# A change to a kernel

A Trainium2 kernel in raw Bass. Each change is traced through the code before it is run; then its result is given, and at the end why.

## The inputs

From the reference program:

~~~python
kernel_name = 'mk_xattn_ffn_d1_seqx_r8_d5d75f'
~~~

The reference program's inputs, by name, type and shape:

~~~text
x: float32 [8, 56, 128]
ctx_1024: float32 [8, 1500, 128]
L0_xattn_Wq: float32 [128, 1024]
L0_xattn_Wk: float32 [128, 1024]
L0_xattn_Wv: float32 [128, 1024]
L0_xattn_Wo: float32 [1024, 128]
L0_ffn_phi_w: float32 [2048, 128]
L0_ffn_phi_b: float32 [2048]
L0_ffn_expert_w: float32 [64, 128, 128]
L0_ffn_expert_b: float32 [64, 128]
~~~

## The kernel

This version passes the check below. Parts that the changes do not touch are left out, as marked.

~~~python
from contextlib import ExitStack
import concourse.bass as bass
from concourse import mybir
F32 = mybir.dt.float32
F32R = mybir.dt.float32r
ALU = mybir.AluOpType
ACT = mybir.ActivationFunctionType
AX = mybir.AxisListType
def xattn_softmoe_kernel(
    nc: bass.Bass,
    x: bass.AP,
    ctx_1024: bass.AP,
# ... lines 13 to 21 left out
):
    B, T, D = x.shape
    M = ctx_1024.shape[1]
    INNER = Wq.shape[1]
    DH = 64
    HEADS = INNER // DH
# ... lines 28 to 35 left out
    PT = 2 * T
    TOK = B * T
    EPS = 1e-5
    SCALE = DH ** -0.5
    N_EXP, _, H = expert_w.shape
    SLOTS = phi_w.shape[0]
    P_SLOT = SLOTS // N_EXP
    NS = SLOTS // 128
    EPT = 128 // P_SLOT
    NQ = TOK // PT
    LC = SLOTS // 512
# ... lines 47 to 54 left out
    with ExitStack() as ctx:
# ... lines 56 to 65 left out
        neghalf = sb("neghalf", [128, NQ])
        x_sb = sb("x_sb", [PT, NQ, D])
# ... lines 68 to 73 left out
        lnbuf = sb("lnbuf", [PT, NQ, 6])
        lnmv = sb("lnmv", [PT, NQ, 2])
        lnvar = sb("lnvar", [PT, NQ])
        lnrs = sb("lnrs", [PT, NQ])
        place = [(nc.sbuf_base + 63) // 64 * 64]
        def at(name, shape, dt, address):
            return nc.alloc_sbuf_tensor_at(name, shape, dt, offset=address)
# ... lines 81 to 85 left out
        def take(name, shape, dt=F32):
            address = place[0]
            place[0] += (nbytes(shape) + 31) // 32 * 32
            return at(name, shape, dt, address), address
# ... lines 90 to 102 left out
        ctx_th0, t0_at = take("ctx_th0", [D, M], F32R)
# ... lines 104 to 110 left out
        wqk, wqk_at = take("wqk", [D, HEADS, D])
# ... lines 112 to 121 left out
        wq_sb = at("wq_sb", [D, INNER], F32, pT_h_at)
        wk_sb = at("wk_sb", [D, INNER], F32, pT_h_at + KB4)
        wqT = at("wqT", [128, HEADS // 2, D], F32, pT_h_at + 2 * KB4)
        wkT = at("wkT", [128, HEADS // 2, D], F32, pT_h_at + 3 * KB4)
        xn = at("xn", [PT, NQ, D], F32, pT_h_at + 4 * KB4)
        wv_sb = at("wv_sb", [D, INNER], F32, pT_h_at + 3 * TILE)
        wo_sb = at("wo_sb", [128, HEADS // 2, D], F32, pT_h_at + 3 * TILE + KB4)
        wvT = at("wvT", [128, HEADS // 2, D], F32, pT_h_at + 3 * TILE + 2 * KB4)
        KB8 = 8192
        phi_sb = at("phi_sb", [128, NS, D], F32, wqk_at)
        x2n = at("x2n", [PT, NQ, D], F32, qk_raw_at)
        b_raw = at("b_raw", [128, BW], F32, qk_raw_at + 2048)
        logit = [at("logit0", [PT, SLOTS], F32, wqk_at), at("logit1", [PT, SLOTS], F32, t0_at + KB8),
                 at("logit2", [PT, SLOTS], F32, n0_at), at("logit3", [PT, SLOTS], F32, pT_h_at + KB8)]
        disp = [at("disp0", [PT, SLOTS], F32, t0_at), at("disp1", [PT, SLOTS], F32, t0_at + 2 * KB8),
                at("disp2", [PT, SLOTS], F32, pT_h_at), at("disp3", [PT, SLOTS], F32, pT_l_at + 2048)]
        comb = logit
        stats_at = [qk_raw_at + 2048, qk_raw_at + 2816, n0_at + KB8, n0_at + KB8 + 768]
        dmax = [at(f"dmax{q}", [PT, N_EXP], F32, stats_at[q]) for q in range(NQ)]
        dsum = [at(f"dsum{q}", [PT, N_EXP], F32, stats_at[q] + 256) for q in range(NQ)]
        cmax = [at(f"cmax{q}", [PT, P_SLOT], F32, stats_at[q] + 512) for q in range(NQ)]
        csum = [at(f"csum{q}", [PT, P_SLOT], F32, stats_at[q] + 640) for q in range(NQ)]
# ... lines 144 to 151 stand in the diff
        xt_st = at("xt_st", [128, NS, 6], F32, rbc_at)
        xt_mv = at("xt_mv", [128, NS, 2], F32, rbc_at + 384)
        xt_var = at("xt_var", [128, NS], F32, rbc_at + 512)
        xt_rs = at("xt_rs", [128, NS], F32, rbc_at + 576)
        xt_nb = at("xt_nb", [128, NS], F32, rbc_at + 640)
        x_in = sem("x_in")
        wq_in = sem("wq_in")
        wk_in = sem("wk_in")
        wvo_in = sem("wvo_in")
        zeroed = sem("zeroed")
        ident_ready = sem("ident_ready")
# ... lines 163 to 200 left out
        eb_in = sem("eb_in")
# ... lines 202 to 213 left out
        logit_act = sem("logit_act")
        dmax_dve = sem("dmax_dve")
        cmax_dve = sem("cmax_dve")
        dsub_pool = sem("dsub_pool")
        csub_dve = sem("csub_dve")
        csub_pool = sem("csub_pool")
# ... lines 220 to 222 left out
        csum_dve = sem("csum_dve")
        drec_dve = sem("drec_dve")
        crec_dve = sem("crec_dve")
        disp_pool = sem("disp_pool")
        comb_pool = sem("comb_pool")
        comb_dve = sem("comb_dve")
        last_dmax = sem("last_dmax")
        last_dsub = sem("last_dsub")
# ... lines 231 to 233 left out
        last_disp = sem("last_disp")
        xt_pe = sem("xt_pe")
        combT_pe = sem("combT_pe")
        combT_act = sem("combT_act")
        clip_dve = sem("clip_dve")
        stat_dve = sem("stat_dve")
        mv_dve = sem("mv_dve")
        var_dve = sem("var_dve")
        rs_pool = sem("rs_pool")
# ... lines 243 to 254 left out
        x_v = x.rearrange("(q b) t d -> (b t) q d", b=2)
        out_v = out.rearrange("(q b) t d -> (b t) q d", b=2)
        S0, S1, S2, T0, T1, ACC, M0, M1 = range(8)
        def bank(k):
            return [scores[:, 0, :], scores[:, 1, :], scores[:, 2, :], turned[:, 0, :],
                    turned[:, 1, :], acc[:, :], misc[:, 0, :], misc[:, 1, :]][k]
        RING = (T0, T1, S1, S2)
        LOGIT_BANKS = ((M0, M1, M0, M1), (M1, M0, M1, M0), (M0, M1, M1, S1), RING)
        SLOT_BANKS = (S0, ACC, M1, M0)
        def blocks4(ap, w=128):
            return ap[:, 0:4 * w].rearrange("p (h c) -> p h c", h=4)
# ... lines 266 to 275 stand in the diff
            sp.dma_start(x_sb[:, :, :], x_v).then_inc(x_in, 16)
            for k in range(KB):
                chunks = slice(CPB * k, CPB * k + CPB)
                sp.dma_start(ctx_raw[:, chunks, :], ctx_v[0][:, chunks, :]).then_inc(ctx0_in[k], 16)
            def load_ctx(b):
                sp.wait_ge(ctxT_pe, KB * b)
                sp.wait_ge(ctx_nat, b)
                sp.dma_start(ctx_raw[:, :, :], ctx_v[b]).then_inc(ctx_in, 16)
            load_ctx(1)
            with sp.Fori(1, PAIRS) as i:
                load_ctx(2 * i)
# ... lines 287 to 294 left out
            eb_v = expert_b.rearrange("(k n) h -> n k h", n=EPT)
            for n in range(EPT):
                sp.dma_start(eb[n * P_SLOT:(n + 1) * P_SLOT, :, :],
                             eb_v[n].partition_broadcast(P_SLOT)).then_inc(eb_in, 16)
            for part, (q0, q1) in enumerate(PARTS):
                sp.wait_ge(out_dve, part + 1)
                sp.dma_start(out_v[:, q0:q1, :], out_sb[:, q0:q1, :]).then_inc(stored, 16)
            sp.wait_ge(stored, 16 * len(PARTS))
        @block.gpsimd
        def _(pool):
            gp = nc.gpsimd
            gp.memset(ident[:, :], 0.0).then_inc(zeroed, 1)
            gp.memset(zero[:, :], 0.0).then_inc(zeroed, 1)
            gp.memset(neghalf[:, :], -0.5).then_inc(zeroed, 1)
            pool.wait_ge(zeroed, 3)
            gp.affine_select(out=ident[:, :], in_=ident[:, :], compare_op=ALU.not_equal,
# ... lines 311 to 313 left out
            gp.tensor_tensor(pick[:, :], ident[:, 0:BR], ident[:, 32:32 + BR], ALU.add).then_inc(pick_ready, 1)
            def split_ctx(b, a, first=False):
# ... lines 316 to 321 left out
                gp.tensor_tensor(ctx_nh[a][:, :, :].rearrange("p j d -> p (j d)"),
                                 ctx_raw[:, :, :].rearrange("p j d -> p (j d)"),
                                 zero[0:CK, :].broadcast_to([CK, NC * D]), ALU.add).then_inc(nat_hi, 1)
                pool.wait_ge(nat_hi, b + 1)
                gp.tensor_tensor(ctx_nl[a][:, :, :], ctx_raw[:, :, :],
                                 ctx_nh[a][:, :, :].bitcast(F32), ALU.subtract).then_inc(ctx_nat, 1)
            def split_qk(i):
                pool.wait_ge(qk_lo, 4 * (i + 1))
                wait(pool, scores_pe, KB * 2 * NT * i)
                gp.tensor_tensor(qk_h[1][:, :, :].rearrange("p h t -> p (h t)"),
                                 qk_raw[:, :, :].rearrange("p h t -> p (h t)"),
                                 zero[:, :].broadcast_to([D, ROWS]), ALU.add).then_inc(qkb_hi, 1)
                pool.wait_ge(qkb_hi, i + 1)
                gp.tensor_tensor(qk_l[1][:, :, :], qk_raw[:, :, :],
                                 qk_h[1][:, :, :].bitcast(F32), ALU.subtract).then_inc(qkb_lo, 1)
# ... lines 337 to 344 left out
            def root(n, q0, q1):
                pool.wait_ge(ln_var, n + 1)
                gp.tensor_tensor(lnrs[:, q0:q1], lnvar[:, q0:q1], neghalf[0:PT, q0:q1],
                                 ALU.pow).then_inc(ln_rs, 1)
            def by_expert(ap):
                return ap[:, :].rearrange("p (n s) -> p n s", n=N_EXP)
            def dispatch_shift(q):
                pool.wait_ge(dmax_dve, q + 1)
                gp.tensor_tensor(by_expert(disp[q]), by_expert(logit[q]),
                                 dmax[q][:, :].unsqueeze(2).broadcast_to([PT, N_EXP, P_SLOT]),
                                 ALU.subtract).then_inc(dsub_pool, 1)
            def dispatch_scale(q):
                pool.wait_ge(drec_dve, q + 1)
                gp.tensor_tensor(by_expert(disp[q]), by_expert(disp[q]),
# ... lines 359 to 365 stand in the diff
                                 ALU.mult).then_inc(comb_pool, 1)
            split_qk(LAST)
            pool.wait_ge(qkb_lo, PAIRS)
            gp.memset(b_raw[:, :], 0.0).then_inc(bias_zero, 1)
            root(1, 0, 2)
            split_ctx(B - 1, 1)
            pool.wait_ge(bias_in, 32)
            gp.tensor_tensor(b_hl[:, :], b_raw[:, :], zero[:, :].broadcast_to([128, BW]),
                             ALU.add).then_inc(bias_hi, 1)
# ... lines 375 to 400 stand in the diff
            tr = nc.tensor.transpose
            def turn_ctx(b, k, m, first=False):
                if first:
                    pe.wait_ge(ctx0_in[k], 16)
                else:
                    pe.wait_ge(ctx_in, 16 * b)
                for c in range(CPB):
                    last = tr(misc[:, m, CK * c:CK * c + CK], ctx_raw[:, CPB * k + c, :], ident[0:CK, 0:CK])
                last.then_inc(ctxT_pe, 1)
            def make_qk(i, r, m):
                for c in range(4):
# ... lines 412 to 428 left out
            turn_weight(wq_sb, 0, S0)
# ... lines 430 to 432 left out
            for q in range(NQ):
                last = tr(bank(ACC)[:, PT * q:PT * q + PT], xn[:, q, :], ident[0:PT, 0:PT])
# ... lines 435 to 443 left out
            head_products(wqT, wkT, 1, ACC)
# ... lines 445 to 483 left out
            def spread_rden(a, grp, m):
                t0, t1 = GROUPS[grp]
                for t in range(t0, t1):
                    last = tr(misc[:, m, 128 * (t - t0):128 * (t - t0) + 128],
                              rden[:, a * NT + t:a * NT + t + 1].broadcast_to([128, 128]), ident[:, :])
# ... lines 489 to 507 left out
            def logits(q, c):
                o = bank(LOGIT_BANKS[q][c])[0:PT, :]
                mm(o, x2nT[:, PT * q:PT * q + PT], phiT[:, 512 * c:512 * c + 512], start=True, stop=False)
                for e in range(512 // BW):
                    row = 512 // BW * c + e
                    last = mm(o[:, BW * e:BW * e + BW], pick[:, row:row + 1].broadcast_to([128, PT]),
                              b_hl[:, :], start=False, stop=(e == 512 // BW - 1))
                last.then_inc(logit_pe, 1)
            def early(a, t, mid):
                b = B - 2 + a
                at_ = (a, t, mid)
                if at_ == (0, 0, True):
                    pe.wait_ge(rbc_act, 2 * b - 1)
                    pe.wait_ge(y_act, 2)
                    turn_y(0, 2, M0)
                if at_ == (0, 0, False):
# ... lines 524 to 526 left out
                if at_ == (0, 1, True):
                    pe.wait_ge(phi_cp, 1)
                    turn_phi(1, M1)
                if at_ == (0, 2, True):
                    pe.wait_ge(rbc_act, 2 * b)
                    turn_phi(2, M0)
                if at_ == (0, 3, True):
                    pe.wait_ge(phi_cp, 3)
                    turn_phi(3, M0)
                if at_ == (0, 4, True):
                    pe.wait_ge(ctxT_lo, KB * (b + 1) + 1)
                    turn_x2n(1, 0, 2, M1)
                if at_ == (0, 5, True):
# ... lines 540 to 545 left out
                if at_ == (0, 6, True):
                    pe.wait_ge(ctxT_lo, KB * (b + 1) + 3)
                    logits(0, 1)
                if at_ == (1, 0, True):
                    pe.wait_ge(y_act, LAST)
                    logits(0, 2)
                if at_ == (1, 0, False):
                    pe.wait_ge(rbc_act, 2 * b - 1)
                    logits(0, 3)
                if at_ == (1, 1, True):
                    pe.wait_ge(logit_act, 3)
                    turn_y(2, LAST, M0)
                if at_ == (1, 2, True):
                    pe.wait_ge(rbc_act, 2 * b)
                    logits(1, 0)
                if at_ == (1, 2, False):
                    pe.wait_ge(x1_dve, 2)
                    logits(1, 1)
                if at_ == (1, 3, True):
                    pe.wait_ge(logit_act, LC + 1)
                    logits(1, 2)
                if at_ == (1, 3, False):
                    pe.wait_ge(logit_act, LC + 2)
                    logits(1, 3)
                if at_ == (1, 4, True):
                    pe.wait_ge(logit_act, LC + 3)
                    turn_x2n(2, 2, LAST, M1)
                if at_ == (1, 5, True):
                    pe.wait_ge(logit_act, 2 * LC)
                    pe.wait_ge(x2nT_act, 2)
                    logits(2, 0)
                if at_ == (1, 5, False):
                    logits(2, 1)
                if at_ == (1, 6, True):
                    pe.wait_ge(logit_act, 2 * LC + 2)
                    logits(2, 2)
            def half(i, a, first=False, last=False):
                b = i * 2 + a
                ending = isinstance(i, int) and i == LAST
                for t in range(NT):
# ... lines 586 to 600 left out
                    if first:
                        if t == 0:
# ... lines 603 to 607 left out
                            turn_weight(wv_sb, 0, ACC)
# ... lines 609 to 612 left out
                        if t == 1:
                            pe.wait_ge(setup_act, 5)
                            turn_weight(wv_sb, 1, ACC)
                            pe.wait_ge(qk_lo, 2)
                            make_qk(0, 3, 1)
                        if t == 2:
                            pe.wait_ge(setup_dve, 6)
                            head_products(wvT, wo_sb, 0, ACC)
                            pe.wait_ge(qk_lo, 3)
                            head_products(wvT, wo_sb, 2, M0)
                            pe.wait_ge(qk_lo, 4)
                            turn_ctx(1, 0, 1)
                        if t == 3:
                            pe.wait_ge(setup_act, 6)
                            head_products(wvT, wo_sb, 1, ACC)
# ... lines 628 to 636 left out
                    elif t >= 4 and last:
                        share = (b, a, 0, range(4 * t - 16, 4 * t - 12))
                    elif t >= 4:
                        share = (b, a, 0, range(3 * t - 12, 3 * t - 9))
                    elif t == 0 and not first:
# ... lines 642 to 656 left out
                    if t == 1 and not first:
                        pe.wait_ge(rden_dve, b * 2)
                        pe.wait_ge(rbc_act, b * 2 - 1)
                        if ending:
                            pe.wait_ge(*((logit_act, LC) if a else (x1_dve, 1)))
                        spread_rden(1 - a, 1, a)
                    if 2 <= t <= 4 and not last and not first:
# ... lines 664 to 666 left out
                        elif k == 1:
                            wait(pe, rbc_act, b * 2)
                        elif a == 0:
# ... lines 670 to 687 left out
                    if t == 6:
# ... lines 689 to 695 left out
                        elif not last:
                            pe.wait_ge(qk_lo, (i + 1) * 4 + 3)
                        else:
                            pe.wait_ge(logit_act, 2 * LC + 1)
# ... lines 700 to 704 left out
            with pe.Fori(1, LAST) as i:
                half(i, 0)
                half(i, 1)
            half(LAST, 0)
            half(LAST, 1, last=True)
            def slots_in(q, r):
                for k in range(4 * r, 4 * r + 4):
                    last = mm(bank(SLOT_BANKS[r])[:, 128 * (k % 4):128 * (k % 4) + 128],
                              disp[q][:, 128 * k:128 * k + 128], x2n[:, q, :],
                              start=(q == 0 and k % 4 == 0), stop=(q == LAST),
                              skip_group_check=True)
# ... lines 716 to 732 stand in the diff
                                  ident[0:PT, 0:PT])
                    last.then_inc(combT_pe, 1)
            G = B * NT
            turn_probs(G - 1, 1, 0)
            turn_probs(G - 1, 1, 1)
            pe.wait_ge(logit_act, 2 * LC + 3)
            pe.wait_ge(rden_dve, 2 * B)
            spread_rden(1, 1, 1)
            turn_probs(G - 1, 1, 2)
            logits(2, 3)
            context_product(B - 1, 1, 1, range(NC))
            pe.wait_ge(oT_dve, 2 * B)
            project(0)
            project(1).then_inc(y_pe, 1)
            pe.wait_ge(disp_pool, 1)
            slots_in(0, 0)
            pe.wait_ge(y_act, PAIRS)
            turn_y(LAST, NQ, M0)
            slots_in(0, 1)
            pe.wait_ge(rbc_act, 2 * B)
            slots_in(0, 2)
            turn_x2n(3, LAST, NQ, M0)
            pe.wait_ge(x2nT_act, 3)
            pe.wait_ge(logit_act, 3 * LC)
# ... lines 757 to 776 stand in the diff
                last.then_inc(xtT_pe, 1)
            def experts(r):
                pe.wait_ge(xtT_act, r + 1)
                for k in range(4 * r, 4 * r + 4):
                    for e in range(EPT):
                        p = slice(P_SLOT * e, P_SLOT * e + P_SLOT)
                        last = mm(bank(SLOT_BANKS[r])[p, 128 * (k % 4):128 * (k % 4) + 128],
                                  xtT[:, k, p], ew[:, EPT * k + e, :], start=True, stop=True)
# ... lines 785 to 790 stand in the diff
                    last = mm(o, yt[:, k, :], combT[:, k, tokens], start=(k == 0), stop=(k == NS - 1))
                if r == 3:
                    last.then_inc(y2_pe, 1)
            def turn_y2(part):
                pe.wait_ge(y2_act, part + 1)
                q0, q1 = PARTS[part]
                for q in range(q0, q1):
                    last = tr(bank(OUT_BANKS[part])[0:PT, D * (q - q0):D * (q - q0) + D],
# ... lines 799 to 827 stand in the diff
            act.dma_start(wk_sb[:, :], Wk).then_inc(wk_in, 16)
            act.dma_start(wv_sb[:, :], Wv).then_inc(wvo_in, 16)
            act.dma_start(wo_sb[:, :, :], Wo.rearrange("(j p) n -> p j n", p=128)).then_inc(wvo_in, 16)
            act.wait_ge(ln_var, 1)
            nc.scalar.activation(lnvar[:, :], lnvar[:, :], ACT.Sqrt).then_inc(ln_std, 1)
            def copy_out(n, dst, k, scale=None):
                act.wait_ge(setup_pe, n)
                if scale:
                    return nc.scalar.mul(dst, blocks4(bank(k)), scale).then_inc(setup_act, 1)
                return nc.scalar.copy(dst, blocks4(bank(k))).then_inc(setup_act, 1)
            def hi_ctx(b, a, k, m):
# ... lines 839 to 863 left out
                act.wait_ge(y_pe, i + 1)
                nc.scalar.copy(yT[:, bass.ds(i * PT, PT)], misc[:, 0, 0:PT]).then_inc(y_act, 1)
            def copy_phi(n, k):
                act.wait_ge(phi_pe, n + 1)
                nc.scalar.copy(phiT[:, 512 * n:512 * n + 512], bank(k)).then_inc(phi_cp, 1)
            def copy_x2nT(n, q0, q1, k):
                act.wait_ge(x2nT_pe, n)
                nc.scalar.copy(x2nT[:, PT * q0:PT * q1], bank(k)[:, 0:PT * (q1 - q0)]).then_inc(x2nT_act, 1)
            def copy_logits(q, c):
                act.wait_ge(logit_pe, LC * q + c + 1)
                nc.scalar.copy(logit[q][:, 512 * c:512 * c + 512],
# ... lines 875 to 881 stand in the diff
                act.wait_ge(dsub_pool, q + 1)
                nc.scalar.activation(disp[q][:, :], disp[q][:, :], ACT.Exp).then_inc(dexp_act, 1)
            def last_dispatch_exp(c):
                cols = slice(512 * c, 512 * c + 512)
# ... lines 886 to 895 stand in the diff
                if at_ == (0, 0, False):
                    copy_phi(0, M1)
                if at_ == (0, 1, True):
                    copy_phi(1, M1)
                if at_ == (0, 2, True):
                    copy_phi(2, M0)
                if at_ == (0, 3, True):
                    copy_phi(3, M0)
                if at_ == (0, 4, True):
                    copy_x2nT(1, 0, 2, M1)
                if at_ == (0, 5, True):
                    copy_logits(0, 0)
                if at_ == (0, 6, True):
                    copy_logits(0, 1)
                if at_ == (1, 0, True):
                    copy_logits(0, 2)
                if at_ == (1, 0, False):
                    copy_logits(0, 3)
                if at_ == (1, 2, True):
# ... lines 915 to 925 stand in the diff
                    copy_logits(2, 0)
                if at_ == (1, 5, False):
                    copy_logits(2, 1)
                if at_ == (1, 6, True):
                    copy_logits(2, 2)
            def half(i, a, first=False, last=False):
                b = i * 2 + a
                ending = isinstance(i, int) and i == LAST
                for t in range(NT):
                    g = b * NT + t
                    u = (a + t) % 2
# ... lines 937 to 945 left out
                    if first:
                        if t == 0:
                            hi_qk(0, 1, 1)
                            copy_out(8, wqk[:, 8:16:2, :], T0, SCALE)
                            copy_out(10, wvT[:, 0:4, :], ACC)
# ... lines 951 to 953 left out
                        if t == 2:
                            copy_out(12, wvo[:, 0:8:2, :], ACC)
                            hi_ctx(1, 1, 0, 1)
                        if t == 3:
                            copy_out(14, wvo[:, 1:8:2, :], ACC)
# ... lines 959 to 980 left out
            copy_out(6, wqk[:, 0:8:2, :], T1, SCALE)
            hi_qk(0, 0, 0)
            half(0, 0, first=True)
            half(0, 1)
            with act.Fori(1, LAST) as i:
                half(i, 0)
                half(i, 1)
            half(LAST, 0)
            half(LAST, 1, last=True)
            G = B * NT
            hi_probs(G - 1, 1, NT - 1, 0)
# ... lines 992 to 1012 stand in the diff
                    nc.scalar.activation(xt[:, k, :], xt[:, k, :], ACT.Tanh, bias=xt_nb[:, k:k + 1],
                                         scale=xt_rs[:, k:k + 1]).then_inc(tanh_act, 1)
            def copy_xtT(r):
                act.wait_ge(xtT_pe, r + 1)
                nc.scalar.copy(xtT[:, 4 * r:4 * r + 4, :], blocks4(bank(RING[r]))).then_inc(xtT_act, 1)
            def copy_y2(part):
                q0, q1 = PARTS[part]
                act.wait_ge(y2_pe, part + 1)
# ... lines 1021 to 1042 stand in the diff
            def layernorm(n, src, q0, q1):
                for q in range(q0, q1):
                    s = v.bn_stats(lnbuf[:, q, :], src[:, q, :])
                s.then_inc(ln_stat, 1)
                dve.wait_ge(ln_stat, n + 1)
                for q in range(q0, q1):
                    s = v.bn_aggr(lnmv[:, q, :], lnbuf[:, q, :])
                s.then_inc(ln_mv, 1)
                dve.wait_ge(ln_mv, n + 1)
                v.tensor_scalar_add(lnvar[:, q0:q1], lnmv[:, q0:q1, 1], EPS).then_inc(ln_var, 1)
                if n == 0:
                    dve.wait_ge(ln_std, 1)
                    v.reciprocal(lnrs[:, :], lnvar[:, :]).then_inc(ln_rs, 1)
            def layernorm_apply(n, src, dst, q0, q1, done):
# ... lines 1057 to 1059 left out
                for q in range(q0, q1):
                    s = v.tensor_scalar(dst[:, q, :], src[:, q, :], lnmv[:, q, 0:1], lnrs[:, q:q + 1],
                                        ALU.subtract, ALU.mult)
                s.then_inc(done, 1)
            dve.wait_ge(x_in, 16)
            layernorm(0, x_sb, 0, NQ)
            layernorm_apply(0, x_sb, xn, 0, NQ, xn_ready)
            def copy_out(n, dst, k, scale=None):
                dve.wait_ge(setup_pe, n)
                if scale:
                    return v.tensor_scalar(dst, blocks4(bank(k)), scale, None, ALU.mult).then_inc(setup_dve, 1)
                return v.tensor_copy(dst, blocks4(bank(k))).then_inc(setup_dve, 1)
            def lo_ctx(b, a, k, m):
                dve.wait_ge(ctxT_hi, KB * b + (k + 1))
                cols = slice(KW * k, KW * k + KW)
                v.tensor_tensor(ctx_tl[a][:, cols], misc[:, m, 0:KW], ctx_th[a][:, cols].bitcast(F32),
                                ALU.subtract).then_inc(ctxT_lo, 1)
            def lo_qk(i, r, m):
# ... lines 1078 to 1080 left out
                v.tensor_tensor(qk_l[0][:, hs, :], both[:, 0], qk_h[0][:, hs, :].bitcast(F32),
                                ALU.subtract).then_inc(qk_lo, 1)
# ... lines 1083 to 1090 left out
            def lo_probs(g, u, t, k):
                dve.wait_ge(pT_hi, KB * g + (k + 1))
                dst = slice(CPB * k, CPB * k + CPB)
                v.tensor_tensor(pT_l[0:CK, t, dst, :],
                                turned[0:CK, (KB * u + k) % 2, :].rearrange("p (c r) -> p c r", c=CPB),
                                pT_h[0:CK, t, dst, :].bitcast(F32), ALU.subtract).then_inc(pT_lo, 1)
# ... lines 1097 to 1101 left out
            def normalise(n, a, grp):
# ... lines 1103 to 1106 left out
                v.tensor_tensor(oT_cols[:, a, 128 * t0:128 * t1], acc[:, 0:w], rbc[:, 0:w],
                                ALU.mult).then_inc(oT_dve, 1)
# ... lines 1109 to 1112 left out
                                ALU.add).then_inc(x1_dve, 1)
                dve.wait_ge(x1_dve, n)
                layernorm(n, x_sb, q0, q1)
            def by_expert(ap):
                return ap.rearrange("p (n s) -> p n s", s=P_SLOT)
            def by_slot(ap):
                return ap.rearrange("p (n s) -> p s n", s=P_SLOT)
            def dispatch_max(q):
                dve.wait_ge(logit_act, LC * (q + 1))
                v.tensor_reduce(dmax[q][:, :], by_expert(logit[q][:, :]), AX.X, ALU.max).then_inc(dmax_dve, 1)
            def combine_max(q):
                dve.wait_ge(logit_act, LC * (q + 1))
# ... lines 1125 to 1132 stand in the diff
            def dispatch_sum(q):
                dve.wait_ge(dexp_act, q + 1)
                v.tensor_reduce(dsum[q][:, :], by_expert(disp[q][:, :]), AX.X, ALU.add).then_inc(dsum_dve, 1)
                dve.wait_ge(dsum_dve, q + 1)
                v.reciprocal(dsum[q][:, :], dsum[q][:, :]).then_inc(drec_dve, 1)
# ... lines 1138 to 1144 stand in the diff
                cols, experts = slice(512 * c, 512 * c + 512), slice(EPB * c, EPB * c + EPB)
                return (by_expert(logit[LAST][:, cols]), by_expert(disp[LAST][:, cols]),
                        dmax[LAST][:, experts], dsum[LAST][:, experts])
            def last_shift(c):
                lg, dp, mx, _ = last_part(c)
                dve.wait_ge(logit_act, LC * LAST + c + 1)
                v.tensor_reduce(mx, lg, AX.X, ALU.max).then_inc(last_dmax, 1)
                dve.wait_ge(last_dmax, c + 1)
                v.tensor_tensor(dp, lg, mx.unsqueeze(2).broadcast_to([PT, EPB, P_SLOT]),
                                ALU.subtract).then_inc(last_dsub, 1)
            def last_scale(c):
                _, dp, _, sm = last_part(c)
                dve.wait_ge(last_dexp, c + 1)
                v.tensor_reduce(sm, dp, AX.X, ALU.add).then_inc(last_dsum, 1)
                dve.wait_ge(last_dsum, c + 1)
                v.reciprocal(sm, sm).then_inc(last_drec, 1)
                dve.wait_ge(last_drec, c + 1)
                v.tensor_tensor(dp, dp, sm.unsqueeze(2).broadcast_to([PT, EPB, P_SLOT]),
                                ALU.mult).then_inc(last_disp, 1)
            def early(a, t):
                if (a, t) == (0, 1):
                    residual(1, 0, 2, M0)
                if (a, t) == (0, 2):
                    layernorm_apply(1, x_sb, x2n, 0, 2, x2n_dve)
                if (a, t) == (1, 1):
# ... lines 1170 to 1182 stand in the diff
                b = i * 2 + a
                ending = isinstance(i, int) and i == LAST
                for t in range(NT):
                    g = b * NT + t
                    u = (a + t) % 2
                    row_max(g, u)
                    if not (first and t == 0):
                        lo_probs(g - 1, 1 - u, (t - 1) % NT, 0)
                    if a == 0 and t == 0 and not first:
                        lo_qk(i, 3, 1)
                    if a == 1 and t == 1 and not last:
# ... lines 1194 to 1203 left out
                    if first:
# ... lines 1205 to 1208 left out
                        if t == 1:
                            copy_out(11, wvT[:, 4:8, :], ACC)
                            lo_qk(0, 3, 1)
                        if t == 2:
                            copy_out(13, wvo[:, 8:16:2, :], M0)
# ... lines 1214 to 1226 left out
            copy_out(1, wqT[:, 0:4, :], S0)
            lo_ctx(0, 0, 0, 1)
            dve.wait_ge(setup_pe, 3)
            v.tensor_copy(xnT[:, :], bank(ACC)[:, 0:TOK]).then_inc(setup_dve, 1)
# ... lines 1231 to 1233 left out
            copy_out(7, wqk[:, 1:8:2, :], ACC, SCALE)
            lo_qk(0, 0, 0)
            half(0, 0, first=True)
            half(0, 1)
            with dve.Fori(1, LAST) as i:
                half(i, 0)
                half(i, 1)
            half(LAST, 0)
            half(LAST, 1, last=True)
            G = B * NT
            invert(G, 1, 1)
            lo_probs(G - 1, 1, NT - 1, 0)
            lo_probs(G - 1, 1, NT - 1, 1)
# ... lines 1247 to 1260 stand in the diff
                v.tensor_scalar(xt[:, ks, :], blocks4(bank(SLOT_BANKS[r])), -33000.0, 65000.0,
                                ALU.max, ALU.min).then_inc(clip_dve, 1)
                dve.wait_ge(clip_dve, r + 1)
                for k in range(4 * r, 4 * r + 4):
                    s = v.bn_stats(xt_st[:, k, :], xt[:, k, :])
                s.then_inc(stat_dve, 1)
                dve.wait_ge(stat_dve, r + 1)
                for k in range(4 * r, 4 * r + 4):
                    s = v.bn_aggr(xt_mv[:, k, :], xt_st[:, k, :])
                s.then_inc(mv_dve, 1)
                dve.wait_ge(mv_dve, r + 1)
                v.tensor_scalar_add(xt_var[:, ks], xt_mv[:, ks, 1], EPS).then_inc(var_dve, 1)
            def slot_bias(r):
                ks = slice(4 * r, 4 * r + 4)
                dve.wait_ge(rs_pool, r + 1)
                v.scalar_tensor_tensor(xt_nb[:, ks], xt_mv[:, ks, 0], -1.0, xt_rs[:, ks],
                                       ALU.mult, ALU.mult).then_inc(nb_dve, 1)
            def add_expert_bias(r):
# ... lines 1279 to 1312 stand in the diff
            for part, (q0, q1) in enumerate(PARTS):
                dve.wait_ge(y2turn_pe, part + 1)
                v.tensor_tensor(out_sb[:, q0:q1, :], x_sb[:, q0:q1, :],
                                bank(OUT_BANKS[part])[0:PT, 0:D * (q1 - q0)].rearrange("p (q d) -> p q d", d=D),
                                ALU.add).then_inc(out_dve, 1)
_INS = ['x', 'ctx_1024', 'L0_xattn_Wq', 'L0_xattn_Wk', 'L0_xattn_Wv', 'L0_xattn_Wo',
        'L0_ffn_phi_w', 'L0_ffn_phi_b', 'L0_ffn_expert_w', 'L0_ffn_expert_b']
_OUTS = [((8, 56, 128), 'float32')]
def kernel(**inputs):
    import numpy as _np
    import concourse.bacc as _bacc
# ... lines 1324 to 1338 left out
~~~

## The check

Each version is built for the chip and then run in the instruction-level simulator with its race detector on. The run must end, and the outputs must be finite and agree with the reference within bounds. A version can fail by a data race, a semaphore race, a deadlock, NaN or inf, wrong values, a read of memory that it has not written, or a refusal by the build. The simulator fills memory that was never written with NaN and refuses most reads of bytes that still belong to an earlier tile.

## Change 1, to the kernel above

~~~diff
--- before.py
+++ after.py
@@ -144,8 +144,8 @@
         combT = at("combT", [128, NS, TOK], F32, pT_h_at + 2 * KB8)
         ew = at("ew", [D, N_EXP, H], F32, pT_l_at + 3 * TILE)
         eb = at("eb", [128, NS, H], F32, n1_at)
-        xt = at("xt", [128, NS, D], F32, wqk_at)
-        xtT = at("xtT", [128, NS, 128], F32, t0_at)
+        xt = at("xt", [128, NS, D], F32, t0_at)
+        xtT = at("xtT", [128, NS, 128], F32, wqk_at)
         yt = at("yt", [128, NS, H], F32, t0_at + 2 * KB8)
         y2T = at("y2T", [H, TOK], F32, oT_at)
         out_sb = at("out_sb", [PT, NQ, D], F32, oT_at + 2048)
@@ -266,10 +266,9 @@
         def rounds_of_qk(t):
             return min(4, -(-(-(-128 * (t + 1) // T)) // 4))
         LAST = PAIRS - 1
-        COMB_ORDER = (0, 1, LAST, 2)
         HALF = SLOTS // 2
-        OUT_BANKS = (M0, S0, ACC)
-        PARTS = ((0, LAST - 1), (LAST, NQ), (LAST - 1, LAST))
+        OUT_BANKS = (M0, S0)
+        PARTS = ((0, LAST), (LAST, NQ))
         block = ctx.enter_context(nc.Block())
         @block.sync
         def _(sp):
@@ -359,7 +358,7 @@
                                  dsum[q][:, :].unsqueeze(2).broadcast_to([PT, N_EXP, P_SLOT]),
                                  ALU.mult).then_inc(disp_pool, 1)
             def combine_scale(q, end=SLOTS):
-                pool.wait_ge(crec_dve, COMB_ORDER.index(q) + 1)
+                pool.wait_ge(crec_dve, q + 1)
                 part = comb[q][:, 0:end].rearrange("p (n s) -> p n s", s=P_SLOT)
                 gp.tensor_tensor(part, part,
                                  csum[q][:, :].unsqueeze(1).broadcast_to([PT, end // P_SLOT, P_SLOT]),
@@ -375,26 +374,35 @@
             pool.wait_ge(bias_hi, 1)
             gp.tensor_tensor(b_hl[32:64, :], b_raw[32:64, :], b_hl[32:64, :].bitcast(F32),
                              ALU.subtract).then_inc(bias_lo, 1)
+            def combine_shift(q):
+                pool.wait_ge(cmax_dve, q + 1)
+                if q == LAST:
+                    pool.wait_ge(last_dsub, LC)
+                gp.tensor_tensor(by_expert(comb[q]), by_expert(logit[q]),
+                                 cmax[q][:, :].unsqueeze(1).broadcast_to([PT, N_EXP, P_SLOT]),
+                                 ALU.subtract).then_inc(csub_pool, 1)
+            def slot_root(r):
+                pool.wait_ge(var_dve, r + 1)
+                gp.tensor_tensor(xt_rs[:, 4 * r:4 * r + 4], xt_var[:, 4 * r:4 * r + 4], neghalf[:, 0:4],
+                                 ALU.pow).then_inc(rs_pool, 1)
             dispatch_shift(0)
             root(2, 2, LAST)
             dispatch_scale(0)
+            combine_scale(0)
             dispatch_shift(1)
-            combine_scale(0)
             dispatch_scale(1)
+            dispatch_shift(2)
             root(3, LAST, NQ)
-            dispatch_shift(2)
+            combine_shift(2)
+            dispatch_scale(2)
             combine_scale(1)
-            dispatch_scale(2)
-            pool.wait_ge(cmax_dve, 3)
-            gp.tensor_tensor(by_expert(comb[2]), by_expert(logit[2]),
-                             cmax[2][:, :].unsqueeze(1).broadcast_to([PT, N_EXP, P_SLOT]),
-                             ALU.subtract).then_inc(csub_pool, 1)
-            for r in range(4):
-                pool.wait_ge(var_dve, r + 1)
-                gp.tensor_tensor(xt_rs[:, 4 * r:4 * r + 4], xt_var[:, 4 * r:4 * r + 4], neghalf[:, 0:4],
-                                 ALU.pow).then_inc(rs_pool, 1)
-            combine_scale(LAST)
+            slot_root(0)
+            combine_shift(LAST)
+            slot_root(1)
             combine_scale(2, HALF)
+            slot_root(2)
+            slot_root(3)
+            combine_scale(LAST, HALF)
         @block.tensor
         def _(pe):
             mm = nc.tensor.matmul
@@ -716,17 +724,16 @@
                 if q == LAST:
                     last.then_inc(xt_pe, 1)
             def turn_comb(q):
-                pe.wait_ge(comb_pool, COMB_ORDER.index(q) + 1)
+                pe.wait_ge(comb_pool, q + 1)
                 for r in range(4):
-                    n = 4 * COMB_ORDER.index(q) + r
-                    if q == 2 and r == 2:
-                        pe.wait_ge(comb_dve, 1)
+                    if q >= 2 and r == 2:
+                        pe.wait_ge(comb_dve, q - 1)
                     if q == 0:
                         pe.wait_ge(logit_act, 3 * LC + r + 1)
-                    elif q == LAST:
+                    elif (q == 2 and r < 2) or (q == 3 and r >= 2):
                         pe.wait_ge(xtT_act, r + 1)
                     else:
-                        pe.wait_ge(combT_act, n - 3)
+                        pe.wait_ge(combT_act, 4 * q + r - 3)
                     for c in range(4):
                         k = 4 * r + c
                         last = tr(bank(RING[r])[:, PT * c:PT * c + PT], comb[q][:, 128 * k:128 * k + 128],
@@ -757,20 +764,22 @@
             for c in range(LC):
                 logits(3, c)
             slots_in(0, 3)
-            turn_comb(0)
             pe.wait_ge(disp_pool, 2)
             for r in range(4):
                 slots_in(1, r)
             pe.wait_ge(disp_pool, 3)
-            for r in range(3):
+            for r in range(2):
                 slots_in(2, r)
                 pe.wait_ge(last_disp, r + 1)
                 slots_in(3, r)
-                if r == 1:
-                    turn_comb(1)
+            turn_comb(0)
+            turn_comb(1)
+            slots_in(2, 2)
             slots_in(2, 3)
+            pe.wait_ge(last_disp, 3)
+            slots_in(3, 2)
             def turn_xt(r):
-                pe.wait_ge(combT_act, 4 + r + 1)
+                pe.wait_ge(combT_act, (4 if r < 2 else 8) + r + 1)
                 pe.wait_ge(tanh_act, 4 * r + 4)
                 for c in range(4):
                     last = tr(bank(RING[r])[:, 128 * c:128 * c + 128], xt[:, 4 * r + c, :], ident[:, :])
@@ -785,6 +794,8 @@
                 last.then_inc(yt_pe, 1)
             def combine(part, r):
                 pe.wait_ge(yt_dve, max(r, part) + 1)
+                if part == 0:
+                    pe.wait_ge(combT_act, 8 + r + 1)
                 tokens = slice(PT * PARTS[part][0], PT * PARTS[part][1])
                 o = bank(SLOT_BANKS[part])[:, 0:tokens.stop - tokens.start]
                 for k in range(4 * r, 4 * r + 4):
@@ -799,29 +810,28 @@
                               y2T[:, PT * q:PT * q + PT], ident[:, :])
                 last.then_inc(y2turn_pe, 1)
             pe.wait_ge(ew_in, 16)
-            for r in range(4):
-                turn_xt(r)
-                if r == 0:
-                    pe.wait_ge(last_disp, 4)
-                    slots_in(3, 3)
-                if r >= 2:
-                    combine(0, r - 2)
-                experts(r)
+            turn_xt(0)
+            pe.wait_ge(last_disp, 4)
+            slots_in(3, 3)
+            experts(0)
+            turn_xt(1)
+            experts(1)
+            turn_comb(2)
+            turn_xt(2)
+            combine(0, 0)
+            experts(2)
+            turn_xt(3)
+            combine(0, 1)
+            experts(3)
             turn_comb(LAST)
             combine(0, 2)
             combine(0, 3)
-            turn_comb(2)
             for r in range(4):
-                pe.wait_ge(combT_act, 8 + r + 1)
+                pe.wait_ge(combT_act, 12 + r + 1)
                 combine(1, r)
                 if r == 1:
                     turn_y2(0)
-            for r in range(4):
-                pe.wait_ge(combT_act, 12 + r + 1)
-                combine(2, r)
-                if r == 1:
-                    turn_y2(1)
-            turn_y2(2)
+            turn_y2(1)
         @block.scalar
         def _(act):
             act.dma_start(wq_sb[:, :], Wq).then_inc(wq_in, 16)
@@ -875,7 +885,7 @@
                                bank(LOGIT_BANKS[q][c])[0:PT, :]).then_inc(logit_act, 1)
             def copy_combT(q):
                 for r in range(4):
-                    act.wait_ge(combT_pe, 4 * COMB_ORDER.index(q) + r + 1)
+                    act.wait_ge(combT_pe, 4 * q + r + 1)
                     nc.scalar.copy(combT[:, 4 * r:4 * r + 4, PT * q:PT * q + PT],
                                    blocks4(bank(RING[r]), PT)).then_inc(combT_act, 1)
             def dispatch_exp(q):
@@ -886,10 +896,10 @@
                 act.wait_ge(last_dsub, c + 1)
                 nc.scalar.activation(disp[LAST][:, cols], disp[LAST][:, cols], ACT.Exp).then_inc(last_dexp, 1)
             def combine_exp(q):
-                if q == 2:
-                    act.wait_ge(csub_pool, 1)
+                if q >= 2:
+                    act.wait_ge(csub_pool, q - 1)
                 else:
-                    act.wait_ge(csub_dve, min(q, 2) + 1)
+                    act.wait_ge(csub_dve, q + 1)
                 nc.scalar.activation(comb[q][:, :], comb[q][:, :], ACT.Exp).then_inc(cexp_act, 1)
             def early(a, t, mid):
                 at_ = (a, t, mid)
@@ -915,11 +925,13 @@
                     copy_logits(1, 0)
                 if at_ == (1, 2, False):
                     copy_logits(1, 1)
+                    dispatch_exp(0)
                 if at_ == (1, 3, True):
                     copy_logits(1, 2)
                 if at_ == (1, 3, False):
                     copy_logits(1, 3)
-                    dispatch_exp(0)
+                if at_ == (1, 4, False):
+                    combine_exp(0)
                 if at_ == (1, 4, True):
                     copy_x2nT(2, 2, LAST, M1)
                 if at_ == (1, 5, True):
@@ -992,21 +1004,23 @@
             hi_probs(G - 1, 1, NT - 1, 1)
             copy_rbc(2 * B, 1, 1)
             hi_probs(G - 1, 1, NT - 1, 2)
-            combine_exp(0)
             copy_logits(2, 3)
             dispatch_exp(1)
+            combine_exp(1)
             copy_y(LAST)
-            combine_exp(1)
+            dispatch_exp(2)
             copy_x2nT(3, LAST, NQ, M0)
             copy_logits(3, 0)
             copy_logits(3, 1)
-            dispatch_exp(2)
             copy_logits(3, 2)
             last_dispatch_exp(0)
             copy_logits(3, 3)
             last_dispatch_exp(1)
+            combine_exp(2)
+            last_dispatch_exp(2)
+            last_dispatch_exp(3)
             copy_combT(0)
-            last_dispatch_exp(2)
+            copy_combT(1)
             def tanh_slots(r):
                 act.wait_ge(nb_dve, r + 1)
                 for k in range(4 * r, 4 * r + 4):
@@ -1021,22 +1035,18 @@
                 nc.scalar.copy(y2T[:, PT * q0:PT * q1],
                                bank(SLOT_BANKS[part])[:, 0:PT * (q1 - q0)]).then_inc(y2_act, 1)
             tanh_slots(0)
-            last_dispatch_exp(3)
-            copy_combT(1)
-            combine_exp(2)
             copy_xtT(0)
+            combine_exp(LAST)
             tanh_slots(1)
-            combine_exp(LAST)
             copy_xtT(1)
+            copy_combT(2)
             tanh_slots(2)
             copy_xtT(2)
             tanh_slots(3)
             copy_xtT(3)
             copy_combT(LAST)
             copy_y2(0)
-            copy_combT(2)
             copy_y2(1)
-            copy_y2(2)
         @block.vector
         def _(dve):
             v = nc.vector
@@ -1125,8 +1135,7 @@
                 v.tensor_reduce(cmax[q][:, :], by_slot(logit[q][:, :]), AX.X, ALU.max).then_inc(cmax_dve, 1)
             def combine_shift(q):
                 dve.wait_ge(cmax_dve, q + 1)
-                if q < LAST:
-                    dve.wait_ge(dsub_pool, q + 1)
+                dve.wait_ge(dsub_pool, q + 1)
                 v.tensor_tensor(by_expert(comb[q][:, :]), by_expert(logit[q][:, :]),
                                 cmax[q][:, :].unsqueeze(1).broadcast_to([PT, N_EXP, P_SLOT]),
                                 ALU.subtract).then_inc(csub_dve, 1)
@@ -1138,7 +1147,7 @@
             def combine_sum(q):
                 dve.wait_ge(cexp_act, q + 1)
                 v.tensor_reduce(csum[q][:, :], by_slot(comb[q][:, :]), AX.X, ALU.add).then_inc(csum_dve, 1)
-                dve.wait_ge(csum_dve, COMB_ORDER.index(q) + 1)
+                dve.wait_ge(csum_dve, q + 1)
                 v.reciprocal(csum[q][:, :], csum[q][:, :]).then_inc(crec_dve, 1)
             EPB = N_EXP // LC
             def last_part(c):
@@ -1170,13 +1179,14 @@
                     dispatch_max(0)
                 if (a, t) == (1, 2):
                     residual(2, 2, LAST, M0)
+                    combine_max(0)
                 if (a, t) == (1, 3):
                     layernorm_apply(2, x_sb, x2n, 2, LAST, x2n_dve)
-                    combine_max(0)
+                    dispatch_sum(0)
                 if (a, t) == (1, 4):
                     combine_shift(0)
                 if (a, t) == (1, 5):
-                    dispatch_sum(0)
+                    combine_sum(0)
                 if (a, t) == (1, 6):
                     dispatch_max(1)
             def half(i, a, first=False, last=False):
@@ -1247,14 +1257,14 @@
             normalise(2 * B - 1, 1, 0)
             lo_probs(G - 1, 1, NT - 1, 2)
             combine_max(1)
-            combine_sum(0)
             combine_shift(1)
+            dispatch_sum(1)
             normalise(2 * B, 1, 1)
-            dispatch_sum(1)
             dispatch_max(2)
+            combine_max(2)
             residual(3, LAST, NQ, M0)
             layernorm_apply(3, x_sb, x2n, LAST, NQ, x2n_dve)
-            combine_sum(1)
+            dispatch_sum(2)
             def slot_stats(r):
                 ks = slice(4 * r, 4 * r + 4)
                 dve.wait_ge(xt_pe, r + 1)
@@ -1279,34 +1289,35 @@
                 dve.wait_ge(yt_pe, r + 1)
                 v.tensor_tensor(yt[:, 4 * r:4 * r + 4, :], blocks4(bank(SLOT_BANKS[r])),
                                 eb[:, 4 * r:4 * r + 4, :], ALU.add).then_inc(yt_dve, 1)
+            def combine_scale_upper(q):
+                dve.wait_ge(crec_dve, q + 1)
+                upper = by_expert(comb[q][:, HALF:])
+                v.tensor_tensor(upper, upper, csum[q][:, :].unsqueeze(1).broadcast_to([PT, N_EXP // 2, P_SLOT]),
+                                ALU.mult).then_inc(comb_dve, 1)
             last_shift(0)
             last_shift(1)
-            dispatch_sum(2)
+            combine_sum(1)
             last_scale(0)
-            combine_max(2)
             last_shift(2)
             last_scale(1)
+            last_shift(3)
             slot_stats(0)
-            last_shift(3)
+            combine_max(LAST)
             slot_bias(0)
             last_scale(2)
             last_scale(3)
             slot_stats(1)
-            combine_max(LAST)
+            combine_sum(2)
             slot_bias(1)
+            combine_scale_upper(2)
             slot_stats(2)
-            combine_shift(LAST)
+            dve.wait_ge(eb_in, 16 * EPT)
+            add_expert_bias(0)
             slot_stats(3)
             slot_bias(2)
-            dve.wait_ge(eb_in, 16 * EPT)
-            add_expert_bias(0)
             combine_sum(LAST)
             slot_bias(3)
-            combine_sum(2)
-            dve.wait_ge(crec_dve, NQ)
-            v.tensor_tensor(by_expert(comb[2][:, HALF:]), by_expert(comb[2][:, HALF:]),
-                            csum[2][:, :].unsqueeze(1).broadcast_to([PT, N_EXP // 2, P_SLOT]),
-                            ALU.mult).then_inc(comb_dve, 1)
+            combine_scale_upper(LAST)
             add_expert_bias(1)
             add_expert_bias(2)
             add_expert_bias(3)
~~~

### Trace

**Step 1. The diff in order.**
- `xt` moves to `t0_at` and `xtT` to `wqk_at`.
- `COMB_ORDER` goes. `OUT_BANKS` becomes (M0, S0) and `PARTS` becomes ((0,3),(3,4)).
- Pool: `combine_scale` counts `crec_dve` by q. New `combine_shift(2)` and `combine_shift(LAST)` appear, with `slot_root(r)` interleaved. `dispatch_shift(2)` moves ahead of `root(3)`, and both last combine scales cover HALF.
- PE: `turn_comb` gets new waits, comb 0 and 1 are turned after `slots_in(3, 1)`, the order of turn_xt/experts/combine is new, and `combine` waits on `combT_act`.
- ACT: `combine_exp` uses `csub_pool` for q>=2. `dispatch_exp(0)` moves to (1,2,False) and `combine_exp(0)` to (1,4,False). The tail is reordered.
- DVE: max, sum and shift calls move, `combine_scale_upper` is new, and `combine_shift(LAST)` leaves for Pool.

**Step 2. New addresses.** SLOTS = 2048, so NS = 16 and xt, xtT, each logit and each disp take 8192 bytes. xt now lies on disp0 and stops at `t0_at + KB8`, where logit1 begins. Its first writer is `slot_stats(0)`, after `xt_pe` 1. That increment sits on `slots_in(3, 0)`, which PE issues after all four `slots_in(0, r)`. Matmuls complete in program order, so disp0 has been read. xtT lies on comb0. `copy_xtT(0)` waits `xtT_pe` 1, from `turn_xt(0)`, and `turn_comb(0)` precedes that on PE. yt still covers disp1, read by `slots_in(1, r)` long before `yt_pe` 1. No live bytes are overwritten.

**Step 3. Semaphore counts.** DVE takes combine_max as 0, 1, 2, 3, so `cmax_dve` 3 and 4 are what Pool wants. DVE shifts 0 and 1 give `csub_dve` 1, 2, and Pool gives `csub_pool` 1, 2 for q = 2, 3, matching `q - 1`. ACT issues combine_exp 0, 1, 2, 3. combine_sum runs 0, 1, 2, 3, so `csum_dve` and `crec_dve` equal q+1. Pool scales 0, 1, 2, 3, giving `comb_pool` q+1. The upper halves give `comb_dve` 1 and 2, which `pe.wait_ge(comb_dve, q - 1)` reads at r == 2. Columns 0..1023 are chunks k 0..7, i.e. r 0 and 1, so the HALF split agrees.

**Step 4. RING banks.** Bank r carries in turn:
- r = 0,1: logits(3), comb0, comb1, xt, comb2, comb3.
- r = 2,3: logits(3), comb0, comb1, comb2, xt, comb3.

comb1 waits `combT_act` 4+r-3 = r+1, the copy of comb0. turn_xt(0) waits 5 and turn_xt(1) waits 6, the copies of comb1. comb2 with r<2 waits `xtT_act` r+1. With r = 2,3 it waits 7, 8, again copies of comb1. turn_xt(2) waits 11 and turn_xt(3) waits 12, the copies of comb2. comb3 with r<2 waits 9, 10, and with r>=2 waits `xtT_act` 3, 4. Each wait names the bank's latest reader.

**Step 5. Slot and output banks.** `combine(0, 0)` restarts S0, whose previous content was experts(0). It waits `yt_dve` 1, after add_expert_bias(0) read it. Its width is 3*112 = 336 columns, inside 512. `combine(1, 0)` uses ACC and waits `yt_dve` max(0,1)+1 = 2. turn_y2(0) writes 384 columns of M0 after `combine(0, 3)` waited `yt_dve` 4. turn_y2(1) reuses S0 after `y2_act` 2, past `copy_y2(0)`. No other group opens in S0 between the pieces of combine(0), so no other start flag clears its bits. The combT columns are covered by `combT_act` 9..12 and 13..16.

**Step 6. Is disp2 written too early?** disp2 is at `pT_h_at`, which the last context products read. `root(3)` used to stand before `dispatch_shift(2)`. The shift still waits `dmax_dve` 3, and `dispatch_max(2)` follows `normalise(2 * B, 1, 1)` on DVE, which consumes the final accumulation in ACC. normalise's wait is left out, but it reads that product's result and sits in the same place as before. The same order protects cmax2. The removed wait was not the deciding one.

**Step 7. Deadlock over the tail.** Pool's `dispatch_scale(1)` needs `drec_dve` 2. dispatch_sum(1) needs only `dexp_act` 2, and ACT's `combine_exp(1)` needs combine_shift(1), which stands earlier on DVE. `root(3)` needs residual(3), which follows copy_y(LAST), and dispatch_scale(2) comes later, so there is no cycle.
ACT's combine_exp(2) needs Pool's combine_shift(2) and then frees last_dispatch_exp(2) and (3). DVE before last_scale(2) needs only `xt_pe` 1, `logit_act` 16 and `rs_pool` 1. Pool reaches slot_root(0) after crec 2 and drec 3, both earlier on DVE. slot_bias(1) needs slot_root(1), behind Pool's shift of LAST, which needs `cmax_dve` 4 and `last_dsub` 4; both are issued already.
PE's experts(0) needs only nb 1, tanh and copy_xtT(0), so add_expert_bias(0) is fed. Then slot_stats(3), `slot_bias(2)`, turn_xt(2), combine_sum(LAST) with cexp 4, slot_bias(3), and turn_xt(3) run through. combine(0, 1) needs `yt_dve` 2, behind crec 4 on DVE, which is satisfied. The printed tail drains.

**Step 8. The early calls in the last half.** dispatch_exp(0) at (1,2,False) needs Pool's shift 0, fed by DVE at (1,1). dispatch_sum(0) at DVE (1,3) comes after it. combine_exp(0) at ACT (1,4,False) needs DVE's combine_shift(0) at (1,4), so ACT now waits on DVE within one t. If DVE's early call followed a `lo_probs` whose `hi_probs` comes after ACT's False call, there would be a cycle. Those lines of both half bodies are left out, so this stays a risk and not a finding. combine_sum(0) at (1,5) follows both.

**Step 9. In-place comb2 on Pool.** `dispatch_shift(2)` reads logit2 on Pool, and `combine_shift(2)` overwrites it two instructions later. Between them stands only `ln_var` 4, then `cmax_dve` 3. Does either prove `dsub_pool` 3? No: residual(3) hangs on copy_y(LAST), which precedes dispatch_exp(2), and combine_max(2) does not wait on Pool. Previously dispatch_scale(2) with `drec_dve` 3 stood between and proved it.
Only Pool's own order covers this write after read. The Trainium skill (GPSIMD Engine Reference) says core k starts N+1 only when it has finished its share of N, and that the hazard is a read of partitions another core wrote. Here both instructions touch the same 112 partitions, so each core overwrites only bytes that it read itself. The chip is safe by that account. The passing code does put `pool.wait_ge(qkb_lo, PAIRS)` before a memset over qk_raw, so a stricter detector is conceivable; the skill does not state its rule.

**Step 10. comb3 and DVE.** Pool's combine_shift(LAST) waits `last_dsub` LC and `cmax_dve` 4, covering every DVE reader of logit3. The DVE combine_shift is now called only for 0 and 1, so waiting `dsub_pool` 1 and 2 is right. combine_scale_upper waits `crec_dve` 3, then 4, and its halves are disjoint from Pool's columns. Its operands are SBUF fp32 on the same start partition, which is legal.

**Step 11. Weighing.** Counts, banks, aliases and the printed tail all agree. The riskiest new access is Pool's in-place `combine_shift(2)`, closed on the chip, by the skill's account, by each Q7 core finishing its share first. Second is the unseen position of the (1,4) calls. The forecast is a pass; a detector complaint over comb2 would be the likeliest failure, followed by a hang in the last half.

Verdict before the run: it passes the check (chance of passing: 69 in 100).

### Result

The version passed the check.

## Why change 1 passed

A near version failed with a data race:

~~~text
RaceCondition: Single-core race (core 0)
WRITE(xt_113) without proper synchronization with prior op READ(logit0_86) which is PE instruction #2213, but this WRITE is only synchronized with PE instructions through #2204.
Prior Instruction I-2626 :  PE Matmult wait:S[logit_act]>=13 out=[dt.float32@turned_set:[[1024, 128], [1, 112]]] in=[dt.float32@ident_set:[[128, 112], [1, 112]], dt.float32@logit0_86_set:[[2048, 112], [1, 128]]] start_tensor_calc=True stop_tensor_calc=True is_transpose=True tile_size=(128, 128) tile_position=(0, 0) 
[cut]
~~~

From that version to this one:

~~~diff
--- before.py
+++ after.py
@@ -145,6 +145,6 @@
         ew = at("ew", [D, N_EXP, H], F32, pT_l_at + 3 * TILE)
         eb = at("eb", [128, NS, H], F32, n1_at)
-        xt = at("xt", [128, NS, D], F32, wqk_at)
-        xtT = at("xtT", [128, NS, 128], F32, t0_at)
+        xt = at("xt", [128, NS, D], F32, t0_at)
+        xtT = at("xtT", [128, NS, 128], F32, wqk_at)
         yt = at("yt", [128, NS, H], F32, t0_at + 2 * KB8)
         y2T = at("y2T", [H, TOK], F32, oT_at)
~~~

The riskiest pairing is the new owner of each reused 8192-byte region against the reordered PE reads. `slot_stats(0)` writes `xt` after `dve.wait_ge(xt_pe, r + 1)`, here `xt_pe` 1, raised by `slots_in(3, 0)`. This change moves `turn_comb(0)` behind `slots_in(3, 1)`, so that wait no longer proves comb0 was read.

The near version kept `xt` at `wqk_at`, on logit0. Its message names WRITE(xt_113) against READ(logit0_86), PE #2213, with PE known only through #2204. The reader waits `logit_act` >= 13, which is `3 * LC + r + 1` for r = 0 in `turn_comb(0)`.

Here `xt` is at `t0_at`, on disp0. Its PE reads are the four `slots_in(0, r)`, all issued before `slots_in(3, 0)`, and the Trainium skill (TensorE) says matmuls complete in program order. `xtT` takes `wqk_at`. `copy_xtT(0)` waits `xtT_pe` 1 from `turn_xt(0)`, which follows `turn_comb(0)`. In the earlier passing kernel `turn_comb(0)` stood before `slots_in(3, 0)`, so `xt_pe` 1 covered it.

The deciding rule, from message and code: a write by another engine than the reader's needs a wait on an increment at or after the last read.

The trace in hindsight. The forecast was right. Step 2 decided it, placing `xt` on disp0 and `xtT` on comb0 behind the right PE increments. Step 7 is false twice. "needs only `xt_pe` 1, `logit_act` 16 and `rs_pool` 1": DVE before `last_scale(2)` also waits `cexp_act` 2 and `last_dexp` 1 and 2. "experts(0) needs only nb 1, tanh and copy_xtT(0)": PE first waits `last_disp` 4 for `slots_in(3, 3)`. Neither closes a cycle. Steps 6, 8 and 9 rested partly on left-out lines. The pass settles step 8's hang doubt and shows that the checker accepts step 9's in-place Pool shift; it settles nothing about the chip.

To carry over. When PE reads are moved past the instruction whose semaphore releases a reused SBUF region, check that every read of the old tenant still precedes that increment, for each buffer placed there.
